# A change to a kernel

A Trainium2 kernel in Tile for eight cores. Each change is traced through the code before it is run; then its result is given, and at the end why.

## The inputs

From the reference program:

~~~python
kernel_name = 'mk_adj_preln_d1_adj_1024_3eb9f1'
~~~

The reference program's inputs, by name, type and shape, before any split over the cores:

~~~text
x: bfloat16 [128, 120, 1024]
adj: bfloat16 [120, 120]
L0_gnn_W1: bfloat16 [1024, 128]
L0_gnn_b1: bfloat16 [128]
L0_gnn_W2: bfloat16 [128, 1024]
L0_gnn_b2: bfloat16 [1024]
L0_gnn_g_w: bfloat16 [128, 120]
L0_gnn_g_b: bfloat16 [128]
L0_gnn_th_w: bfloat16 [128, 120]
L0_gnn_th_b: bfloat16 [128]
L0_gnn_ph_w: bfloat16 [128, 120]
L0_gnn_ph_b: bfloat16 [128]
L0_gnn_wo_w: bfloat16 [120, 128]
L0_gnn_wo_b: bfloat16 [120]
L0_gnn_bn_gamma: bfloat16 [120]
L0_gnn_bn_beta: bfloat16 [120]
L0_gnn_bn_mean: bfloat16 [120]
L0_gnn_bn_var: bfloat16 [120]
~~~

## The kernel

This version passes the check below. Parts that the changes do not touch are left out, as marked.

~~~python
from concourse import bass, mybir
from concourse.libnrt import PhysicalAddress, get_dma_mask_from_physical, logical_to_physical_core_id
F32 = mybir.dt.float32
BF = mybir.dt.bfloat16
I32 = mybir.dt.int32
Alu = mybir.AluOpType
Act = mybir.ActivationFunctionType
AX = mybir.AxisListType
N = 120
def input_shard_spec():
    return {"x": (("core_a", "core_b", "hbm"), None, None)}
CHK=(15,31,47,63,79,95,103,111)
def make_ident(nc,sb):
    idf=sb.tile([128,128],F32,name="idf")
    nc.gpsimd.memset(idf[:],0.0)
    nc.gpsimd.affine_select(out=idf[:],in_=idf[:],compare_op=Alu.not_equal,fill=1.0,base=0,pattern=[[-1,128]],channel_multiplier=1)
    idb=sb.tile([128,128],BF,name="idb")
    nc.vector.tensor_copy(idb[:],idf[:])
    return idf,idb
def make_HT(nc,sb,idf):
    HT=[sb.tile([N+2,N+5],F32,name=f"HT{i}") for i in range(3)]
    for t in HT:
        nc.gpsimd.memset(t[:,N:N+2],0.0)
        nc.gpsimd.tensor_copy(t[:,N+2:N+4],idf[:N+2,N:N+2])
    nc.gpsimd.tensor_copy(HT[0][:,N:N+1],idf[:N+2,0:1])
    return HT
def setup_M(nc,sb,ps,adj,idf,idb,H0):
    a16=sb.tile([N,N],BF,name="a16")
    nc.sync.dma_start(out=a16[:],in_=adj[:,:])
    ones=sb.tile([N,1],BF,name="ones16"); nc.vector.memset(ones[:],1.0)
    onesf=sb.tile([N,1],F32,name="onesf"); nc.vector.memset(onesf[:],1.0)
    pat=ps.tile([N,N],F32,name="pa",tag="py")
    nc.tensor.matmul(pat[:],lhsT=a16[:],rhs=idb[:N,:N],start=True,stop=False)
    nc.tensor.matmul(pat[:],lhsT=idb[:N,:N],rhs=a16[:],start=False,stop=True)
    As=sb.tile([N,N],F32,name="As")
    dg=sb.tile([N,1],F32,name="dg"); rs=sb.tile([N,1],F32,name="rs")
    nc.vector.tensor_scalar(As[:],pat[:],0.5,None,op0=Alu.mult)
    nc.vector.reduce_sum(rs[:],pat[:],axis=AX.X)
    ra=sb.tile([N,1],F32,name="ra")
    nc.vector.tensor_reduce(ra[:],pat[:],axis=AX.X,op=Alu.add,apply_absolute_value=True)
    tmp=sb.tile([N,N],F32,name="tmpd")
    nc.vector.tensor_mul(tmp[:],a16[:],idf[:N,:N])
    nc.vector.reduce_sum(dg[:],tmp[:],axis=AX.X)
    deg=sb.tile([N,1],F32,name="deg")
    nc.vector.tensor_sub(deg[:],rs[:],dg[:])
    sq=sb.tile([N,1],F32,name="sqd")
    nc.scalar.activation(sq[:],deg[:],Act.Sqrt)
    y=sb.tile([N,1],F32,name="yd")
    nc.vector.reciprocal(y[:],sq[:])
    t=sb.tile([N,1],F32,name="td")
    nc.vector.tensor_scalar(t[:],y[:],y[:],deg[:],op0=Alu.mult,op1=Alu.mult)
    nc.vector.tensor_scalar(t[:],t[:],-0.5,1.5,op0=Alu.mult,op1=Alu.add)
    di=sb.tile([N,1],F32,name="di")
    nc.vector.tensor_mul(di[:],t[:],y[:])
    B=sb.tile([N,N],F32,name="Bd")
    nc.vector.tensor_scalar(B[:],As[:],di[:],None,op0=Alu.mult)
    gb=sb.tile([N,1],F32,name="gb")
    nc.vector.tensor_scalar(gb[:],ra[:],di[:],di[:],op0=Alu.mult,op1=Alu.mult)
    pt=ps.tile([N,N],F32,name="pt",tag="prr")
    nc.tensor.transpose(pt[:],B[:],idf[:N,:N])
    pg=ps.tile([N,N],F32,name="pgb",tag="pT")
    nc.tensor.matmul(pg[:],lhsT=gb[:].to_broadcast([N,N]),rhs=idf[:N,:N],start=True,stop=True)
    M0=sb.tile([N,N],F32,name="M0")
    nc.vector.tensor_scalar(M0[:],pt[:],di[:],None,op0=Alu.mult)
    nc.vector.tensor_mul(tmp[:],M0[:],M0[:])
    nc.vector.reduce_sum(rs[:],tmp[:],axis=AX.X)
    pf=ps.tile([N,1],F32,name="pf",tag="py")
    nc.tensor.matmul(pf[:],lhsT=rs[:].to_broadcast([N,N]),rhs=onesf[:],start=True,stop=True)
    nc.scalar.activation(sq[:],pf[:],Act.Sqrt,scale=1.0/N)
    bound=sb.tile([N,1],F32,name="bound"); nc.vector.reduce_max(bound[:],pg[:],axis=AX.X)
    nc.vector.reciprocal(y[:],sq[:])
    scl=sb.tile([N,1],F32,name="scl"); nc.vector.tensor_copy(scl[:],y[:])
    nc.vector.tensor_scalar(H0,M0[:],y[:],None,op0=Alu.mult)
    nc.gpsimd.tensor_scalar(bound[:],bound[:],scl[:],0.5,op0=Alu.mult,op1=Alu.mult)
    return scl,bound
def lanczos(nc,sb,ps,HT,H0,idf,fill,mid,minor,after):
    V=nc.vector
    G=64
    RNp=sb.tile([N,G+N],F32,name="RN"); Yp=sb.tile([N,G+N],F32,name="Y")
    nc.gpsimd.memset(RNp[:,0:G],0.0); nc.gpsimd.memset(Yp[:,0:G],0.0)
    RN=RNp[:,G:G+N]; Y=Yp[:,G:G+N]
    TT=[sb.tile([G+4,2*N],F32,name=f"Tt{i}") for i in range(2)]
    for t in TT: nc.gpsimd.memset(t[:],0.0)
    PH=sb.tile([N,N],F32,name="PH"); IV=sb.tile([N,N],F32,name="IV")
    WT=sb.tile([N,N+1,4],F32,name="WT"); ZT=sb.tile([N,N,4],F32,name="ZT")
    U2=sb.tile([N,N+1,2],F32,name="U2")
    E2n=sb.tile([N,N],F32,name="E2n")
    T_=dict(ZT=ZT,E2n=E2n)
    SK=sb.tile([N,N],F32,name="SK"); T_['SK']=SK; nc.gpsimd.memset(SK[:],1.0)
# ... lines 90 to 92 left out
    Hps=ps.tile([N,N],F32,name="Hps")
    nc.tensor.matmul(Hps[:],lhsT=idf[:N,:N],rhs=H0,start=True,stop=False,skip_group_check=True)
    mh=sb.tile([N,1],F32,name="mh"); nc.gpsimd.memset(mh[:],-0.5)
    C=HT[0]; nt=0; Hn=[]; pend=[]; upd=None
    for k in range(N):
        a=k%2; b=1-a
        if k+2 in CHK:
            sq=sb.tile([N,1],F32,name="sqk",bufs=2)
            nc.gpsimd.tensor_tensor(sq[:],PH[:,k:k+1],mh[:],op=Alu.pow)
        r=C[:N,N+a:N+a+1]
        py=ps.tile([N+2,1],F32,name="py")
# ... lines 104 to 107 left out
        q=ps.tile([N,5],F32,name="q",bufs=2)
        nc.tensor.matmul(q[:],lhsT=yv.to_broadcast([N+2,N]),rhs=C[:,N:N+5],start=True,stop=True)
        sl=list(fill(k,RN,PH)) if fill else []
        def slot():
            if sl: sl.pop(0)()
# ... lines 113 to 129 left out
        if k<N-1:
            ju=sb.tile([N,2],F32,name="ju",bufs=2)
            nx=Cn[:N,N+b:N+b+1]
            us,ys=U2[:,k,:],yv[:N,:]
            if k in CHK:
                u3=sb.tile([N,3],F32,name="u3",bufs=2)
# ... lines 136 to 145 left out
        if k<N-1:
            jk=sb.tile([N,4],F32,name="jk",bufs=2)
            V.tensor_tensor(U2[:,k+1,a:a+1],Cn[:N,N+a:N+a+1],WT[:,k,a:a+1],op=Alu.mult)
            slot()
            P=PH[:,k+1:k+2]
            if k in CHK:
                P=sb.tile([N,1],F32,name="Pk",bufs=2)[:]
            V.tensor_tensor_reduce(jk[:],q[:,0:4],ZT[:,k,:],op0=Alu.mult,op1=Alu.add,scale=-1.0,scalar=q[:,4:5],accum_out=P)
            if k in CHK:
                V.tensor_scalar(PH[:,k+1:k+2],P,sq[:],sq[:],op0=Alu.mult,op1=Alu.mult)
                rs=sb.tile([N,1],F32,name="rsk",bufs=2)
# ... lines 157 to 161 left out
        if k%4==3 and k<=N-6:
            pT=ps.tile([G+4,2*N],F32,name="pT")
            nc.tensor.transpose(pT[:,0:N],RNp[:,k-3:k+1+G],idf[:N,:N])
            nc.tensor.transpose(pT[:,N:2*N],Yp[:,k-3:k+1+G],idf[:N,:N])
            T=TT[k//4%2]
# ... lines 167 to 169 left out
        C=Cn
    return RN,PH,T_
K=32;HN=60
def consts(nc,sb,pid):
    c={}
    V=nc.gpsimd
    gi=sb.tile([N,K],I32,name="gi"); V.iota(gi[:],pattern=[[1,K]],base=0,channel_multiplier=K-1)
    c['g']=sb.tile([N,K],F32,name="gf"); V.tensor_copy(c['g'][:],gi[:])
    r8=sb.tile([N,8],I32,name="r8"); V.iota(r8[:],pattern=[[1,8]],base=0,channel_multiplier=0)
    rf=sb.tile([N,8],F32,name="r8f"); V.tensor_copy(rf[:],r8[:])
    rk=sb.tile([N,1],F32,name="rk"); V.tensor_copy(rk[:],rf[:,bass.ds(pid,1)])
    c['RT']=sb.tile([N,2*K+1],F32,name="RTs")
# ... lines 182 to 185 left out
    ji=sb.tile([N,1],I32,name="ji"); nc.gpsimd.iota(ji[:],pattern=[[0,1]],base=N-2,channel_multiplier=-2)
    c['j2']=sb.tile([N,1],F32,name="jf"); nc.gpsimd.tensor_copy(c['j2'][:],ji[:])
    jt=sb.tile([N,N],I32,name="jti"); nc.gpsimd.iota(jt[:],pattern=[[-2,N]],base=N-2,channel_multiplier=0)
    c['jt']=sb.tile([N,N],BF,name="jtb"); nc.gpsimd.tensor_copy(c['jt'][:],jt[:])
    bd=sb.tile([N,N],F32,name="bdf"); nc.gpsimd.memset(bd[:],0.0)
    nc.gpsimd.affine_select(out=bd[:],in_=bd[:],compare_op=Alu.not_equal,fill=1.0,base=0,pattern=[[-1,N]],channel_multiplier=1)
    nc.gpsimd.affine_select(out=bd[:],in_=bd[:],compare_op=Alu.not_equal,fill=-1.0,base=-1,pattern=[[-1,N]],channel_multiplier=1)
    c['bd']=sb.tile([N,N],BF,name="bdb"); nc.gpsimd.tensor_copy(c['bd'][:],bd[:])
    c['ones']=sb.tile([N,1],BF,name="onesb"); nc.gpsimd.memset(c['ones'][:],1.0)
    return c
def tables(nc,sb,ZT,E2n):
    D=sb.tile([N,N],F32,name="D"); [nc.scalar.copy(D[:,a:N:2],ZT[:,a:N:2,a]) for a in (0,1)]
    E=sb.tile([N,N],F32,name="E"); nc.scalar.activation(E[:,0:N-1],E2n[:,0:N-1],Act.Sqrt,scale=-1.0)
    return D,E
class Sturm:
    G=5
    def __init__(self,nc,sb,pc,c,bound,idb):
        self.nc,self.sb,self.c,self.idb=nc,sb,c,idb
        g=nc.gpsimd
        self.h=sb.tile([N,1],F32,name="h"); g.tensor_scalar(self.h[:],bound[:],2.002/(N*(K-1)),None,op0=Alu.mult)
        self.b0=sb.tile([N,1],F32,name="b0"); g.tensor_scalar(self.b0[:],bound[:],-1.001,None,op0=Alu.mult)
        self.h8=sb.tile([N,1],F32,name="h8"); g.tensor_scalar(self.h8[:],self.h[:],0.125,None,op0=Alu.mult)
        self.L=sb.tile([N,K],F32,name="L"); g.tensor_scalar(self.L[:],c['g'][:],self.h[:],self.b0[:],op0=Alu.mult,op1=Alu.add)
        self.PT=sb.tile([N,N,K],F32,name="PT"); self.S=sb.tile([N,N+1,K],BF,name="ST"); self.X=sb.tile([N,N,K],BF,name="XT")
        g.memset(self.PT[:,0,:],1.0); g.memset(self.S[:,0,:],1.0)
        self.pc=pc
        self.prev=None; self.cur=self.PT[:,0,:]
    def row(self,i):
        return self.PT[:,i,:] if i<N else self.c['RT'][:,K:2*K]
    def step(self,i,ZT,E2n,SK,chk):
        V=self.nc.vector; sb=self.sb
        d=ZT[:,i,i%2:i%2+1]; out=self.row(i+1); cur,prev=self.cur,self.prev
        self.prev,self.cur=cur,out
        if i==0:
            return [lambda: V.tensor_scalar(out,self.L[:],d,None,op0=Alu.subtract)]
        a=sb.tile([N,K],F32,name="at",bufs=2)
        def first():
            V.scalar_tensor_tensor(a[:],self.L[:],d,cur,op0=Alu.subtract,op1=Alu.mult)
            if chk: V.tensor_scalar(E2n[:,i-1:i],E2n[:,i-1:i],SK[:,i-1:i],SK[:,i-1:i],op0=Alu.mult,op1=Alu.mult)
        def second():
            V.scalar_tensor_tensor(out,prev,E2n[:,i-1:i],a[:],op0=Alu.mult,op1=Alu.add)
        return [first,second]
    def rescale(self):
        nc,sb=self.nc,self.sb; g=nc.gpsimd
        u=sb.tile([N,K],F32,name="ru",bufs=2); v=sb.tile([N,K],F32,name="rv",bufs=2)
        nc.scalar.activation(u[:],self.cur,Act.Abs); nc.scalar.activation(v[:],self.prev,Act.Abs)
        g.tensor_tensor(u[:],u[:],v[:],op=Alu.add)
        r=sb.tile([N,K],F32,name="rr",bufs=2)
        def inv(): nc.vector.reciprocal(r[:],u[:])
        def scale():
            a=sb.tile([N,K],F32,name="ra",bufs=2); b=sb.tile([N,K],F32,name="rb",bufs=2)
            nc.vector.tensor_tensor(a[:],self.cur,r[:],op=Alu.mult); nc.vector.tensor_tensor(b[:],self.prev,r[:],op=Alu.mult)
            self.cur,self.prev=a[:],b[:]
        return inv,scale
    def sign(self,a,b):
        if b==N+1:
            self.nc.scalar.activation(self.S[:,N,:],self.row(N),Act.Sign); b=N
        if a<b: self.nc.scalar.activation(self.S[:,a:b,:],self.PT[:,a:b,:],Act.Sign)
    def prod(self,a,b,e):
        e.tensor_tensor(self.X[:,a:b,:],self.S[:,a:b,:],self.S[:,a+1:b+1,:],op=Alu.mult)
    def count(self,a,b):
        self.nc.tensor.matmul(self.pc[:,0:(b-a)*K],lhsT=self.idb[:N,:N],rhs=self.X[:,a:b,:].rearrange("p a k -> p (a k)"),start=a==0,stop=b==N)
    def end(self):
        nc=self.nc
        nc.vector.reduce_sum(self.c['RT'][:,0:K],self.pc[:].rearrange("p (a k) -> p k a",k=K),axis=AX.X)
def eigvals(nc,sb,ps,c,st,between,swap):
    RT=c['RT']; h8,b0=st.h8,st.b0
    c0=sb.tile([N,N],BF,name="c0"); nc.vector.tensor_tensor(c0[:],RT[:,0:1].to_broadcast([N,N]),c['jt'][:],op=Alu.is_le)
    po=ps.tile([N,N],F32,name="poh",tag="py")
    nc.tensor.matmul(po[:],lhsT=c['bd'][:],rhs=c0[:],start=True,stop=True)
    oh=sb.tile([N,N],F32,name="ohs"); nc.vector.tensor_copy(oh[:],po[:])
    pr_=ps.tile([N,2*K+1],F32,name="prow",tag="py")
    nc.tensor.matmul(pr_[:],lhsT=oh[:],rhs=RT[:],start=True,stop=True)
    MY=c['MY']
    ci=sb.tile([N,K],F32,name="cin"); nc.vector.tensor_scalar(ci[:],pr_[:,0:K],c['j2'][:],None,op0=Alu.is_le)
    d=sb.tile([N,K-1],F32,name="cd"); nc.vector.tensor_tensor(d[:],ci[:,0:K-1],ci[:,1:K],op=Alu.subtract)
    ct=sb.tile([N,1],F32,name="ctn"); nc.vector.reduce_sum(ct[:],ci[:],axis=AX.X)
    jd=sb.tile([N,2,K-1],F32,name="jd")
    for e in range(2):
        nc.vector.tensor_tensor_reduce(jd[:,e,:],d[:],pr_[:,K+e:2*K-1+e],op0=Alu.mult,op1=Alu.add,scale=1.0,scalar=0.0,accum_out=MY[:,1+e:2+e])
    nc.vector.scalar_tensor_tensor(MY[:,0:1],ct[:],8.0,pr_[:,2*K:2*K+1],op0=Alu.mult,op1=Alu.add)
    EV=swap(MY)
    between()
    gx=sb.tile([N,1],F32,name="gx"); nc.vector.tensor_reduce(gx[:],EV[:,:,0],axis=AX.X,op=Alu.max)
    gn=sb.tile([N,1],F32,name="gn"); nc.vector.tensor_reduce(gn[:],EV[:,:,0],axis=AX.X,op=Alu.min)
    m=sb.tile([N,2,8],F32,name="evm")
    nc.vector.scalar_tensor_tensor(m[:,0,:],EV[:,:,0],gx[:],EV[:,:,1],op0=Alu.is_equal,op1=Alu.mult)
    nc.vector.scalar_tensor_tensor(m[:,1,:],EV[:,:,0],gn[:],EV[:,:,2],op0=Alu.is_equal,op1=Alu.mult)
    f=sb.tile([N,2],F32,name="evf"); nc.vector.tensor_reduce(f[:],m[:],axis=AX.X,op=Alu.add,apply_absolute_value=True)
    s=sb.tile([N,1],F32,name="evs"); nc.vector.scalar_tensor_tensor(s[:],f[:,0:1],1e-37,f[:,1:2],op0=Alu.add,op1=Alu.add)
    nc.vector.reciprocal(s[:],s[:])
    nc.vector.scalar_tensor_tensor(s[:],f[:,0:1],s[:],gx[:],op0=Alu.mult,op1=Alu.add)
    lam=sb.tile([N,1],F32,name="lam")
    nc.vector.tensor_scalar(lam[:],s[:],h8[:],b0[:],op0=Alu.mult,op1=Alu.add)
    return lam
NS=8;SL=15
class LuSigns:
    def __init__(self,nc,sb,ps,idf,DELB,n=60):
        self.a=(nc,sb,ps,DELB,n); self.j=0
        self.PF=sb.tile([N,n],F32,name="luPT"); nc.gpsimd.tensor_copy(self.PF[:],idf[:N,:n]); self.PT=self.PF[:n,:]
    def solve(self,RN,PH):
        nc,sb,ps,DELB,n=self.a; PT=self.PT; j=self.j
        sq=sb.tile([N,1],F32,name="lusq",bufs=2); nc.scalar.activation(sq[:],PH[:,j:j+1],Act.Sqrt)
        q=sb.tile([N,1],F32,name="luq",bufs=2); nc.gpsimd.tensor_tensor(q[:],RN[:,j:j+1],sq[:],op=Alu.mult)
        y=ps.tile([N,n],F32,name="luy",tag="lu")
        nc.tensor.matmul(y[:,j:n],lhsT=q[:].to_broadcast([N,N]),rhs=self.PF[:,j:n],start=True,stop=True)
        self.y=y
    def update(self):
        for f in self.parts(): f()
    def parts(self):
        nc,sb,ps,DELB,n=self.a; PT=self.PT; j=self.j; self.j+=1; y=self.y
        s2=sb.tile([N,1],F32,name="lus2",bufs=2)
        pv=sb.tile([n,1],F32,name="lupv",bufs=2)
        def first():
            nc.vector.tensor_scalar(s2[:],y[:,j:j+1],0.0,2.0,op0=Alu.is_ge,op1=Alu.mult)
            if j in (14,29,59):
                d=(14,29,59).index(j)
                nc.gpsimd.tensor_scalar(DELB[:,d:d+1],s2[:],-1.0,1.0,op0=Alu.mult,op1=Alu.add)
        def second():
            nc.vector.scalar_tensor_tensor(pv[:],s2[:n,:],-1.0,y[:n,j:j+1],op0=Alu.add,op1=Alu.add)
        def third():
            ys=sb.tile([n,n],F32,name="luys",bufs=2); nc.scalar.copy(ys[:,j+1:n],y[:n,j+1:n])
            rp=sb.tile([n,1],F32,name="lurp",bufs=2); nc.vector.reciprocal(rp[:],pv[:])
            l=sb.tile([n,1],F32,name="lul",bufs=2); nc.gpsimd.tensor_tensor(l[:],PT[:,j:j+1],rp[:],op=Alu.mult)
            u=sb.tile([n,n],F32,name="luu",bufs=2); nc.gpsimd.tensor_tensor(u[:,j+1:n],ys[:,j+1:n],l[:].to_broadcast([n,n-1-j]),op=Alu.mult)
            nc.gpsimd.tensor_tensor(PT[:,j+1:n],PT[:,j+1:n],u[:,j+1:n],op=Alu.subtract)
        return [first] if j==n-1 else [first,second,third]
def xconsts(nc,sb):
    c={}
    ii=sb.tile([N,N],I32,name="xii"); nc.gpsimd.iota(ii[:],pattern=[[1,N]],base=0,channel_multiplier=0)
    c['i']=sb.tile([N,N],F32,name="xif"); nc.gpsimd.tensor_copy(c['i'][:],ii[:])
    c['bw']=sb.tile([N,3,NS],F32,name="xbw"); nc.gpsimd.memset(c['bw'][:],0.0)
    nc.gpsimd.memset(c['bw'][:,0,0:4],1.0)
    for a in (0,1,4,5): nc.gpsimd.memset(c['bw'][:,1,a:a+1],1.0)
    for a in (0,2,4,6): nc.gpsimd.memset(c['bw'][:,2,a:a+1],1.0)
    return c
CUT=[[60]*8,[30,30,30,30,90,90,90,90],[15,15,45,45,75,75,105,105]]
def vprep(nc,sb,E2n,E):
    V=nc.vector; G_=nc.gpsimd; A=nc.scalar
    p={}
    rE=sb.tile([N,N+1],F32,name="rE"); p['rE']=rE
    G_.memset(rE[:],1.0)
    V.reciprocal(rE[:,1:N],E[:,0:N-1])
    Ep=sb.tile([N,N+1],F32,name="Ep"); G_.memset(Ep[:],0.0); A.copy(Ep[:,1:N],E[:,0:N-1])
    CM=sb.tile([N,2,N],F32,name="CM"); p['CM']=CM
    G_.tensor_tensor(CM[:,0,:],Ep[:,0:N],rE[:,1:N+1],op=Alu.mult)
    G_.tensor_tensor(CM[:,1,:],Ep[:,N:0:-1],rE[:,N-1::-1],op=Alu.mult)
    FB=sb.tile([N,2,2,NS,SL+2],F32,name="FBw"); p['FB']=FB
    G_.memset(FB[:,:,0,:,0:1],0.0); G_.memset(FB[:,:,0,:,1:2],1.0)
    G_.memset(FB[:,:,1,:,0:1],1.0); G_.memset(FB[:,:,1,:,1:2],0.0)
    e2s=sb.tile([N,3,NS],F32,name="e2s")
    for L in range(3):
        q=0
        while q<NS:
            w_=1
            while q+w_<NS and CUT[L][q+w_]==CUT[L][q]: w_+=1
            m=CUT[L][q]; G_.tensor_copy(e2s[:,L,q:q+w_],E2n[:,m-1:m].to_broadcast([N,w_])); q+=w_
    p['e2s']=e2s
    XX=sb.tile([N,2,NS,2,4],F32,name="XX"); LL=sb.tile([N,2,NS,4],F32,name="LL"); p['XX']=XX; p['LL']=LL
    G_.memset(LL[:],0.0); G_.memset(XX[:],1.0); G_.memset(XX[:,:,0,0,:],0.0)
    return p
def vectors(nc,sb,ps,xc,D,vp,lam,DELB,scl,idf,early):
    V=nc.vector; G_=nc.gpsimd; A=nc.scalar
    tt=lambda o,a,b,op,e=V: e.tensor_tensor(o,a,b,op=op)
    rE,CM,FB,XX,LL=(vp[n] for n in ('rE','CM','FB','XX','LL'))
    ld=sb.tile([N,N],F32,name="xld"); V.tensor_scalar(ld[:],D[:],-1.0,lam[:],op0=Alu.mult,op1=Alu.add)
    CA=sb.tile([N,2,N],F32,name="CA")
    tt(CA[:,0,:],ld[:],rE[:,1:N+1],Alu.mult); tt(CA[:,1,:],ld[:,N-1::-1],rE[:,N-1::-1],Alu.mult)
    lE=sb.tile([N,3,NS],F32,name="lE"); A.activation(lE[:],vp['e2s'][:],Act.Ln,scale=-2.0)
    def co(Tb,t,d):
        return Tb[:,d,:].rearrange("p (s t) -> p s t",t=SL)[:,:,t].unsqueeze(1).to_broadcast([N,2,NS])
    for t in range(SL):
        a=[sb.tile([N,2,NS],F32,name=f"xa{d}",bufs=2) for d in range(2)]; m=[sb.tile([N,2,NS],F32,name=f"xm{d}",bufs=2) for d in range(2)]
# ... lines 359 to 363 left out
    for s in range(1,NS):
        n=nlev(s); c=s-1
        u=[sb.tile([N,2,2,4],F32,name=f"su{r}",bufs=2) for r in range(2)]
        for so in range(2):
            tt(u[so][:,:,:,0:n],XX[:,:,c,1-so,0:n].unsqueeze(2).to_broadcast([N,2,2,n]),FB[:,:,so,c,SL:SL+2].unsqueeze(3).to_broadcast([N,2,2,n]),Alu.mult)
        o=sb.tile([N,2,2,4],F32,name="so",bufs=2); tt(o[:,:,:,0:n],u[0][:,:,:,0:n],u[1][:,:,:,0:n],Alu.add)
        q=sb.tile([N,2,4],F32,name="sq",bufs=2); q2=sb.tile([N,2,4],F32,name="sr",bufs=2); lg=sb.tile([N,2,4],F32,name="sl",bufs=2)
# ... lines 371 to 376 left out
    P=sb.tile([N,2,NS,SL],F32,name="Pv"); Q=sb.tile([N,2,NS,SL],F32,name="Qv")
# ... lines 378 to 381 left out
    ab=sb.tile([N,2,N],F32,name="abv"); Pf=P[:].rearrange("p d s t -> p d (s t)")
    V.scalar_tensor_tensor(ab[:],Pf,-1.0,Pf,op0=Alu.mult,op1=Alu.max)
    V.tensor_scalar(ab[:],ab[:],1e-18,1e18,op0=Alu.max,op1=Alu.min)
    l=sb.tile([N,2,N],F32,name="lnv"); A.activation(l[:],ab[:],Act.Ln)
    LS=sb.tile([N,NS],F32,name="LS"); tt(LS[:],LL[:,0,:,0],LL[:,1,NS-1::-1,0],Alu.add)
    w=sb.tile([N,N],F32,name="wsel"); tt(w[:],l[:,0,:],l[:,1,N-1::-1],Alu.add)
    w3=w[:].rearrange("p (s t) -> p s t",t=SL); tt(w3,w3,LS[:].unsqueeze(2).to_broadcast([N,NS,SL]),Alu.add)
    wm=sb.tile([N,1],F32,name="wmax"); V.reduce_max(wm[:],w[:],axis=AX.X)
    oh=sb.tile([N,2,N],F32,name="oh")
    V.tensor_scalar(oh[:,0,:],w[:],wm[:],None,op0=Alu.is_ge); V.tensor_scalar(oh[:,1,:],w[:,N-1::-1],wm[:],None,op0=Alu.is_ge)
    oh4=oh[:].rearrange("p d (s t) -> p d s t",t=SL)
    T0=sb.tile([N,2,NS,SL],F32,name="wk0"); T1=sb.tile([N,2,NS,SL],F32,name="wk1")
    tt(T1[:],FB[:,:,1,:,1:SL+1],oh4,Alu.mult,G_)
    OH2=sb.tile([N,2,NS],F32,name="OHs"); V.reduce_sum(OH2[:],oh4,axis=AX.X)
    tt(T0[:],FB[:,:,0,:,1:SL+1],oh4,Alu.mult)
    kt=sb.tile([N,N],F32,name="kt")
    tt(kt[:],oh[:,0,:],xc['i'][:],Alu.mult,G_)
    t2=sb.tile([N,2,8,NS],F32,name="xk2")
    tt(t2[:],XX[:].rearrange("p d s r l -> p d (r l) s"),OH2[:].unsqueeze(2).to_broadcast([N,2,8,NS]),Alu.mult)
    t3=sb.tile([N,2,4,NS],F32,name="lk3"); tt(t3[:],LL[:].rearrange("p d s l -> p d l s"),OH2[:].unsqueeze(2).to_broadcast([N,2,4,NS]),Alu.mult)
    fk=sb.tile([N,2,2],F32,name="fk")
    V.reduce_sum(fk[:,0,:],T0[:].rearrange("p d s t -> p d (s t)"),axis=AX.X)
    xk=sb.tile([N,2,2,4],F32,name="xkk"); V.reduce_sum(xk[:].rearrange("p d r l -> p d (r l)"),t2[:],axis=AX.X)
    lk=sb.tile([N,2,4],F32,name="lkk"); V.reduce_sum(lk[:],t3[:],axis=AX.X)
    V.reduce_sum(fk[:,1,:],T1[:].rearrange("p d s t -> p d (s t)"),axis=AX.X)
    va=sb.tile([N,2,4],F32,name="vka"); vk=sb.tile([N,2,4],F32,name="vk")
# ... lines 408 to 410 left out
    ex=sb.tile([N,2,NS],F32,name="exv"); tt(ex[:],LL[:,:,:,0],lk[:,:,0:1].to_broadcast([N,2,NS]),Alu.subtract)
    V.tensor_scalar(ex[:],ex[:],30.0,None,op0=Alu.min)
    A.activation(ex[:],ex[:],Act.Exp)
    rv=sb.tile([N,2],F32,name="rvv"); V.reciprocal(rv[:],vk[:,:,0])
    ey=sb.tile([N,2,NS],F32,name="eyv"); tt(ey[:],ex[:],rv[:].unsqueeze(2).to_broadcast([N,2,NS]),Alu.mult)
    zp=sb.tile([N,2,NS,SL],F32,name="zp"); tt(zp[:],P[:],ey[:].unsqueeze(3).to_broadcast([N,2,NS,SL]),Alu.mult)
    kx=sb.tile([N,1],F32,name="kx"); V.reduce_sum(kx[:],kt[:],axis=AX.X)
    le=sb.tile([N,N],F32,name="le"); V.tensor_scalar(le[:],xc['i'][:],kx[:],None,op0=Alu.is_le)
    zq=zp[:].rearrange("p d s t -> p d (s t)")
    z=sb.tile([N,N],F32,name="z"); t=sb.tile([N,N],F32,name="zt")
    zb=zq[:,1,N-1::-1]
    tt(t[:],zq[:,0,:],zb,Alu.subtract); tt(t[:],t[:],le[:],Alu.mult); tt(z[:],t[:],zb,Alu.add)
    sq=sb.tile([N,N],F32,name="zsq"); ssq=sb.tile([N,1],F32,name="ssq")
    tt(sq[:],z[:],z[:],Alu.mult); V.reduce_sum(ssq[:],sq[:],axis=AX.X)
    sg=sb.tile([N,2,4],F32,name="sgk"); V.tensor_scalar(sg[:],vk[:],0.0,2.0,op0=Alu.is_ge,op1=Alu.mult); V.tensor_scalar(sg[:],sg[:],-1.0,None,op0=Alu.add)
    av=sb.tile([N,2,4],F32,name="avk"); V.scalar_tensor_tensor(av[:],vk[:],-1.0,vk[:],op0=Alu.mult,op1=Alu.max); V.tensor_scalar(av[:],av[:],1e-18,1e18,op0=Alu.max,op1=Alu.min)
    ll=sb.tile([N,2,4],F32,name="llk"); A.activation(ll[:],av[:],Act.Ln); tt(ll[:],ll[:],lk[:],Alu.add)
    OH=OH2[:,0,:]
    V8=sb.tile([N,3,NS],F32,name="V8"); U8=sb.tile([N,3,NS],F32,name="U8")
    vb=sb.tile([N,NS,4],F32,name="vvb"); vf=sb.tile([N,NS,4],F32,name="vvf")
# ... lines 431 to 442 left out
    def selk(a,nm):
        t=sb.tile([N,3,NS],F32,name="sk"+nm); tt(t[:],a,OH.unsqueeze(1).to_broadcast([N,3,NS]),Alu.mult)
        o=sb.tile([N,3],F32,name="so_"+nm); V.reduce_sum(o[:],t[:],axis=AX.X); return o
    v=selk(V8[:],"v"); le_=selk(lE[:],"e"); bw=selk(xc['bw'][:],"w")
    def mix(b,f,nm):
        d=sb.tile([N,3],F32,name="mx"+nm); tt(d[:],b,f,Alu.subtract); tt(d[:],d[:],bw[:],Alu.mult); tt(d[:],d[:],f,Alu.add); return d
    sgk=mix(sg[:,1,0:3],sg[:,0,0:3],"s"); lnk=mix(ll[:,1,1:4],ll[:,0,1:4],"l")
    sv=sb.tile([N,4],F32,name="sv")
# ... lines 451 to 453 left out
    lss=sb.tile([N,1],F32,name="lss"); A.activation(lss[:],ssq[:],Act.Ln)
    lmn=ps.tile([N,1],F32,name="lmn",tag="pg")
    nc.tensor.matmul(lmn[:],lhsT=lam[:].to_broadcast([N,N]),rhs=idf[:N,N-1:N],start=True,stop=True)
    tl=sb.tile([N,1],F32,name="tl"); tt(tl[:],scl[:],lmn[:],Alu.subtract)
    A.activation(tl[:],tl[:],Act.Ln,scale=8.0*2.0**-24)
    V.scalar_tensor_tensor(tl[:],lss[:],0.5,tl[:],op0=Alu.mult,op1=Alu.add)
    df=sb.tile([N,3],F32,name="df"); V.scalar_tensor_tensor(df[:],le_[:],0.5,lnk[:],op0=Alu.mult,op1=Alu.subtract)
    V.tensor_scalar(df[:],df[:],tl[:],None,op0=Alu.is_le)
    sig=sv[:,3:4]
    for L in (2,1,0):
        d=sb.tile([N,1],F32,name=f"sg{L}"); tt(d[:],sig,sv[:,L:L+1],Alu.subtract)
        V.scalar_tensor_tensor(d[:],d[:],df[:,L:L+1],sv[:,L:L+1],op0=Alu.mult,op1=Alu.add); sig=d[:]
    rn=sb.tile([N,1],F32,name="rn"); A.activation(rn[:],ssq[:],Act.Sqrt); V.reciprocal(rn[:],rn[:])
    V.tensor_mul(rn[:],rn[:],sig)
    ST=sb.tile([N,N],F32,name="STv"); V.tensor_scalar(ST[:],z[:],rn[:],None,op0=Alu.mult)
    return ST,df,sv
D=1024;HID=128;M=512
PB={'f':2,'t':2,'a':2,'y':2}
def weights(nc,sb,ps,ins,idf,idb):
    w={}
    p=lambda n: ins['L0_gnn_'+n]
    w['W1']=sb.tile([128,8,HID],BF,name="W1"); nc.sync.dma_start(out=w['W1'][:],in_=p('W1')[:,:].rearrange("(c p) h -> p c h",p=128))
    w['W2']=sb.tile([HID,D],BF,name="W2"); nc.sync.dma_start(out=w['W2'][:],in_=p('W2')[:,:])
    b2=sb.tile([N,D],BF,name="b2"); nc.sync.dma_start(out=b2[:],in_=p('b2')[:].unsqueeze(0).to_broadcast([N,D])); w['b2']=b2
    col=sb.tile([128,8],BF,name="wcol")
    nc.gpsimd.memset(col[:],0.0)
    for i,n in enumerate(('b1','wo_b','bn_mean','bn_var','bn_gamma','bn_beta')):
        t=p(n); k=t.shape[0]
        nc.sync.dma_start(out=col[0:k,i:i+1],in_=t[:].unsqueeze(1))
    cf=sb.tile([128,8],F32,name="wcolf"); nc.gpsimd.tensor_copy(cf[:],col[:])
    w['b1']=cf[:,0:1]
    for n in ('g','ph','th'):
        a=sb.tile([128,122],BF,name="wa"+n); nc.gpsimd.memset(a[:],0.0)
        nc.sync.dma_start(out=a[:,0:N],in_=p(n+'_w')[:,:]); nc.sync.dma_start(out=a[:,N:N+1],in_=p(n+'_b')[:].unsqueeze(1))
        if n=='th': w['th']=a; continue
        pt=ps.tile([122,128],BF,name="pwt",tag="plu"); nc.tensor.transpose(pt[:],a[:],idb[:])
        o=sb.tile([122,128],BF,name="wT"+n); nc.vector.tensor_copy(o[:],pt[:]); w[n]=o
    wo=sb.tile([N,HID],BF,name="wo"); nc.sync.dma_start(out=wo[:],in_=p('wo_w')[:,:])
    s=sb.tile([N,4],F32,name="bns")
    nc.vector.tensor_scalar(s[:,0:1],cf[:N,3:4],1e-5,None,op0=Alu.add)
    nc.scalar.activation(s[:,1:2],s[:,0:1],Act.Sqrt)
    nc.vector.reciprocal(s[:,0:1],s[:,1:2])
    nc.vector.tensor_mul(s[:,1:2],s[:,0:1],cf[:N,4:5])
    nc.vector.tensor_sub(s[:,2:3],cf[:N,1:2],cf[:N,2:3])
    nc.vector.scalar_tensor_tensor(s[:,3:4],s[:,2:3],s[:,1:2],cf[:N,5:6],op0=Alu.mult,op1=Alu.add)
    w['wos']=sb.tile([N,HID],F32,name="wos"); nc.vector.tensor_scalar(w['wos'][:],wo[:],s[:,1:2],None,op0=Alu.mult)
    w['ic']=sb.tile([N,N+1],F32,name="ic"); nc.vector.tensor_copy(w['ic'][:,0:N],idf[:N,0:N]); nc.vector.tensor_copy(w['ic'][:,N:N+1],s[:,3:4])
    return w
def uweights(nc,sb,ps,w,U,UT,idf):
    w['U']=sb.tile([N,N],BF,name="Ub"); nc.vector.tensor_copy(w['U'][:],U[:])
    iut=sb.tile([N,N],F32,name="iut"); nc.vector.tensor_add(iut[:],UT[:],idf[:N,:N])
    pa=ps.tile([N+1,N],F32,name="piu",tag="a"); nc.tensor.matmul(pa[:],lhsT=w['ic'][:],rhs=iut[:],start=True,stop=True)
    w['IUT']=sb.tile([N+1,N],BF,name="IUT"); nc.vector.tensor_copy(w['IUT'][:],pa[:])
    pb=ps.tile([HID,N],F32,name="pwo",tag="a"); nc.tensor.matmul(pb[:],lhsT=w['wos'][:],rhs=iut[:],start=True,stop=True)
    w['WOT']=sb.tile([HID,N],BF,name="WOT"); nc.vector.tensor_copy(w['WOT'][:],pb[:])
class Pre:
    def __init__(self,nc,sb,x,xs,gate):
        self.a=(nc,sb,x,xs,gate)
        self.h=[sb.tile([128,D],BF,name=f"lnh{i}") for i in range(3)]
        for h in self.h: gate(nc.gpsimd.memset(h[96:128,:],0.0))
        self.st={}
    def load(self,b):
        nc,sb,x,xs,gate=self.a
        nc.sync.dma_start(out=xs[:,b,:],in_=x[b,:,:])
        self.st[b]=sb.tile([N,10],F32,name="lnst",bufs=4)
    def sums(self,b,i):
        nc,sb,x,xs,gate=self.a
        st=self.st[b]; c=512*i
        junk=sb.tile([N,512],BF,name="lnj",bufs=2)
        gate(nc.scalar.activation(junk[:],xs[:,b,c:c+512],Act.Copy,accum_out=st[:,8*i:8*i+1]))
        junk=sb.tile([N,512],BF,name="lnj",bufs=2)
        gate(nc.scalar.activation(junk[:],xs[:,b,c:c+512],Act.Square,accum_out=st[:,8*i+1:8*i+2]))
    def stats(self,b):
        nc,sb,x,xs,gate=self.a
        st=self.st[b]; g=nc.gpsimd
        g.tensor_tensor(st[:,0:2],st[:,0:2],st[:,8:10],op=Alu.add)
        g.tensor_scalar(st[:,2:3],st[:,0:1],-1.0/D,None,op0=Alu.mult)
        g.tensor_tensor(st[:,3:4],st[:,2:3],st[:,2:3],op=Alu.mult)
        g.tensor_scalar(st[:,4:5],st[:,1:2],1.0/D,1e-5,op0=Alu.mult,op1=Alu.add)
        g.tensor_tensor(st[:,4:5],st[:,4:5],st[:,3:4],op=Alu.subtract)
        nc.scalar.activation(st[:,5:6],st[:,4:5],Act.Sqrt)
    def inv(self,b):
        nc,sb,x,xs,gate=self.a
        st=self.st[b]
        nc.vector.reciprocal(st[:,6:7],st[:,5:6])
        nc.gpsimd.tensor_tensor(st[:,7:8],st[:,2:3],st[:,6:7],op=Alu.mult)
    def relu(self,b):
        nc,sb,x,xs,gate=self.a
        st=self.st.pop(b); h=self.h[b%3]
        for c in (0,512): gate(nc.scalar.activation(h[0:N,c:c+512],xs[:,b,c:c+512],Act.Relu,bias=st[:,7:8],scale=st[:,6:7]))
        hT=sb.tile([128,8,128],BF,name="hT",bufs=3)
        nc.sync.dma_start_transpose(out=hT[:],in_=h[:])
        return hT
def pre_proj(nc,ps,w,hT,hw):
    box=[]
    def half(a):
        if a==0: box.append(ps.tile([N,HID],F32,name="phw",tag="plu"))
        ph=box[0]
        for c in range(a,a+4): nc.tensor.matmul(ph[:],lhsT=hT[:,c,0:N],rhs=w['W1'][:,c,:],start=c==0,stop=c==7)
        if a==4: nc.scalar.copy(hw,ph[:])
    return [lambda: half(0),lambda: half(4)]
class Post:
    def __init__(self,nc,sb,ps,w,idf,idb,nbuf=4):
        self.a=(nc,sb,ps,w,idf,idb); self.nbuf=nbuf
        self.X=[];self.K=[];self.G=[]
        for i in range(nbuf):
            X=sb.tile([122,D],BF,name=f"Xa{i}"); nc.gpsimd.memset(X[:],1.0); self.X.append(X)
            K=sb.tile([122,M],BF,name=f"Ka{i}"); nc.gpsimd.memset(K[:],-1.0); self.K.append(K)
            G=sb.tile([128,4,N+1],BF,name=f"Ga{i}"); nc.gpsimd.memset(G[:],1.0); self.G.append(G)
    def bufs(self,b):
        return (q[b%self.nbuf] for q in (self.X,self.K,self.G))
    def h1(self,b,hw):
        nc,sb,ps,w,idf,idb=self.a
        p1=ps.tile([HID,N],F32,name="ph1",tag="a"); nc.tensor.matmul(p1[:],lhsT=hw,rhs=w['U'][:],start=True,stop=True)
        self.H=sb.tile([HID,N],BF,name="h1T",bufs=2); nc.scalar.activation(self.H[:],p1[:],Act.Relu,bias=w['b1'])
        self.xr=sb.tile([N,D],BF,name="Xraw",bufs=2)
    def x(self,b,c):
        nc,sb,ps,w,idf,idb=self.a
        X,K,G=self.bufs(b)
        px=ps.tile([N,512],F32,name="px",tag="a")
        nc.tensor.matmul(px[:],lhsT=self.H[:],rhs=w['W2'][:,c:c+512],start=True,stop=True)
        if b==0:
            nc.vector.tensor_tensor(X[:N,c:c+512],px[:],w['b2'][:,c:c+512],op=Alu.add)
            return
        nc.scalar.copy(self.xr[:,c:c+512],px[:])
        nc.gpsimd.tensor_tensor(X[:N,c:c+512],self.xr[:,c:c+512],w['b2'][:,c:c+512],op=Alu.add)
    def conv(self,b,n,c):
        nc,sb,ps,w,idf,idb=self.a
        X,K,G=self.bufs(b)
        if c==0: self.pool[n]=sb.tile([128,M],BF,name="po"+n,bufs=2)
        pp=ps.tile([128,512],F32,name="pp",tag="a")
        nc.tensor.matmul(pp[:],lhsT=w[n][:N+1,:],rhs=X[:N+1,c:c+512],start=True,stop=True)
        nc.vector.reduce_max(self.pool[n][:,c//2:c//2+256],pp[:].rearrange("p (m t) -> p m t",t=2),axis=AX.X)
    def k(self,b):
        nc,sb,ps,w,idf,idb=self.a
        X,K,G=self.bufs(b)
        pk=ps.tile([N+1,M],F32,name="pk",tag="a"); nc.tensor.matmul(pk[:],lhsT=w['th'][:,0:N+1],rhs=self.pool['ph'][:],start=True,stop=True)
        nc.scalar.copy(K[:N+1,:],pk[:])
    def gw(self,b):
        nc,sb,ps,w,idf,idb=self.a
        X,K,G=self.bufs(b)
        pg=ps.tile([128,4,N],F32,name="pgw",tag="a")
        for c in range(4): nc.tensor.matmul(pg[:,c,:],lhsT=self.pool['g'][:,c*128:(c+1)*128],rhs=w['WOT'][:],start=True,stop=True)
        nc.scalar.copy(G[:,:,0:N],pg[:])
    def f(self,b,c):
        nc,sb,ps,w,idf,idb=self.a
        X,K,G=self.bufs(b)
        if c==0: self.mx=sb.tile([128,8],F32,name="mx",bufs=2)
        pf=ps.tile([128,M],F32,name="pf",tag="f")
        nc.tensor.matmul(pf[:],lhsT=X[:N+1,c*128:(c+1)*128],rhs=K[:N+1,:],start=True,stop=True)
        nc.vector.reduce_max(self.mx[:,c:c+1],pf[:],axis=AX.X)
    def mxt(self,b):
        nc,sb,ps,w,idf,idb=self.a
        X,K,G=self.bufs(b)
        pm=ps.tile([8,128],F32,name="pm",tag="f"); nc.tensor.transpose(pm[:],self.mx[:],idf[:])
        mr=sb.tile([8,128],BF,name="mr",bufs=2); nc.vector.tensor_copy(mr[:],pm[:])
        nc.sync.dma_start(out=X[N+1:N+2,:],in_=mr[:])
        return mr
    def t(self,b,k):
        nc,sb,ps,w,idf,idb=self.a
        X,K,G=self.bufs(b)
        i,c=512*(k//4),k%4
        if k==0: self.P[b]=sb.tile([128,4,D],BF,name="P",bufs=2)
        pf=ps.tile([128,512],F32,name="pft",tag="t")
        nc.tensor.matmul(pf[:],lhsT=K[:,c*128:(c+1)*128],rhs=X[:,i:i+512],start=True,stop=True)
        nc.scalar.activation(self.P[b][:,c,i:i+512],pf[:],Act.Exp)
    def y(self,b,hf,js=(0,1,2,3)):
        nc,sb,ps,w,idf,idb=self.a;V=nc.vector
        X,K,G=self.bufs(b);P=self.P[b]
        if hf==0 and 0 in js:
            self.Yn=sb.tile([128,8,N],BF,name="Yn",bufs=2); self.rd=sb.tile([128,8],F32,name="rd",bufs=2)
            self.o32=sb.tile([N,D],F32,name="o32",bufs=2); self.o=sb.tile([N,D],BF,name="ob",bufs=3)
        if 0 in js: self.py=ps.tile([128,4,N+1],F32,name="pyy",tag="y")
        py=self.py
# ... lines 628 to 634 left out
    def out(self,b,c,xs):
        nc,sb,ps,w,idf,idb=self.a
        X,K,G=self.bufs(b)
        po=ps.tile([N,512],F32,name="pout",tag="y")
# ... lines 639 to 641 left out
        if b>=self.nb-2:
            if c==0: self.oh=[sb.tile([N,512],BF,name=f"oh{h}",bufs=2) for h in range(2)]
# ... lines 644 to 647 left out
    def run(self,nb,xs,hw,store,gather):
        self.pool={}; self.P={}; self.nb=nb
        def h1(b):
            if b<nb: self.h1(b,hw[:,b,:])
        def x(b,c):
            if b<nb: self.x(b,c)
# ... lines 654 to 656 left out
        for b in range(nb+1):
            F=b<nb; B=b>=1; H=b+1<nb
# ... lines 659 to 689 left out
def chip_of(arm):
    me = arm.logical % 8
    node = arm.node_id_4 & 1
    phys = [logical_to_physical_core_id(arm.logical - me + r, node, trn_type="TRN2") for r in range(8)]
    assert phys[me] == arm.pa.phys
    return me, phys
def kernel(tc, ins, outs):
# ... lines 697 to 701 left out
    NL = nb - 3
    land = nc.dram_tensor("land", [7, NL, N, D], BF)
    def depend(one, other, reason):
        kind = mybir.DependencyClass.NoSync if one.ins.engine == other.ins.engine else mybir.DependencyClass.Sync
        info = mybir.DependencyInfo(kind, mybir.DependencyReason.DATA)
        tc.add_manual_dep(one.ins, other.ins.name, info, reason=reason)
    def early(other):
        depend(nc.vector.engine_nop(), other, "wait ahead of the recurrence")
    with tc.sbuf_pool(name="main", bufs=1) as mb:
        idf, idb = make_ident(nc, mb)
        xs = mb.tile([N, nb, D], BF, name="xs")
        hw = mb.tile([N, nb, HID], BF, name="hw")
        Us = mb.tile([N, N], F32, name="Us")
        UTs = mb.tile([N, N], F32, name="UTs")
        with tc.sbuf_pool(name="prep", bufs=1) as sp, tc.psum_pool(name="pps", bufs=1) as pp, tc.sbuf_pool(name="sb0", bufs=1) as sb0:
            xc = xconsts(nc, sb0)
            with tc.sbuf_pool(name="sbe", bufs=1) as sb:
                c = consts(nc, sb, pid)
                c['MY'] = sb0.tile([N, 3], F32, name='MY')
                EV = sb0.tile([N, 8, 3], F32, name='EV')
                with tc.psum_pool(name="ps", bufs=1) as ps:
                    HT = make_HT(nc, sb0, idf)
                    H0 = HT[0][:N, 0:N]
                    scl, bound = setup_M(nc, sb0, ps, ins["adj"], idf, idb, H0)
                    w = weights(nc, mb, pp, ins, idf, idb)
                    todo = []
                    pre = []
                    last = []
                    def gate(one):
                        depend(one, last[-1], "long work between the chain's")
                    def after(k, upd):
                        last.append(upd)
                        if k == 0:
                            pre.append(Pre(nc, sp, x, xs, gate))
                        if k % 2 == 0:
                            return
                        b, p = divmod(k // 2, 3)
                        if p < 2 and b < nb:
                            if p == 0:
                                pre[0].load(b)
                            pre[0].sums(b, p)
                        elif p == 2:
                            if b < nb:
                                pre[0].stats(b)
                            if 1 <= b <= nb:
                                todo.append((k + 10, pre_proj(nc, pp, w, pre[0].relu(b - 1), hw[:, b - 1, :])))
                    DELB = sb0.tile([N, 3], F32, name="DELB")
                    lu = LuSigns(nc, sb0, pp, idf, DELB)
                    st = Sturm(nc, sb, ps.tile([N, 5 * K], F32, name="pc", tag="prr"), c, bound, idb)
                    def minors(k, T):
                        i = k - 1
                        if i < 0:
                            return []
                        if i % 30 == 5 and i > 30:
                            scales[1]()
                        do = st.step(i, T["ZT"], T["E2n"], T["SK"], i - 1 in CHK)
                        if i % 30 == 3 and i > 30:
                            do.append(scales[0])
                        if i % 5 == 2 and i > 6:
                            do.append(lambda: st.prod(i - 7, i - 2, nc.vector))
                        return do
                    def signs(k):
                        i = k - 1
                        if i < 0:
                            return
                        if i in (30, 60, 90):
                            scales[:] = st.rescale()
                        if i % 5 == 4:
                            st.sign(i - 3, i + 2)
                        if i % 5 == 4 and i > 8:
                            st.count(i - 9, i - 4)
                    scales = []
                    def mid(k, RN, PH):
                        if k >= 4 and k % 2 == 0:
                            lu.solve(RN, PH)
                    def fill(k, RN, PH):
                        late = []
                        signs(k - 1)
                        if k >= 4 and k % 2 == 0:
                            late += lu.parts()
                        if k % 6 == 1 and 0 <= k // 6 - 1 < nb:
                            late.append(lambda: pre[0].inv(k // 6 - 1))
                        behind = sum(1 for t in todo if t[0] + 8 <= k)
                        if (k % 4 == 2 or k % 4 == 1 and behind) and todo and todo[0][0] <= k:
                            todo[0][1].pop(0)()
                            if not todo[0][1]:
                                todo.pop(0)
                        return late
                    with tc.manual_schedule(engines={mybir.EngineType.PE, mybir.EngineType.DVE}):
                        RN, PH, T = lanczos(nc, sb0, ps, HT, H0, idf, fill, mid, minors, after)
                    assert not todo
                    while lu.j < 60:
                        lu.solve(RN, PH)
                        lu.update()
                    with tc.collective(replica_groups=[list(range(8))], shared_outs=[EV[:]], sems=1) as cc:
                        def swap(my):
                            n = cc.remote_dma_broadcast_einops(EV[:], my[:], remote_sem=cc.sems[0], repeat="R p f -> S p R f")
                            cc.wait_inc(cc.sems[0], n, acquire=[EV[:]])
                            return EV
                        vp = {}
                        def between():
                            Dd, E = tables(nc, sb0, T["ZT"], T["E2n"])
                            vp.update(vprep(nc, sb0, T["E2n"], E), D=Dd)
                        with tc.manual_schedule(engines={mybir.EngineType.Pool, mybir.EngineType.DVE}):
                            for part in st.step(N - 1, T["ZT"], T["E2n"], T["SK"], N - 2 in CHK):
                                part()
                            st.sign(N - 4, N + 1)
                            st.prod(N - 5, N, nc.vector)
                            st.count(N - 10, N - 5)
                            st.count(N - 5, N)
                            st.end()
                            lam0 = eigvals(nc, sb, ps, c, st, between, swap)
                    lam = sb0.tile([N, 1], F32, name="lamk")
                    nc.vector.tensor_copy(lam[:], lam0[:])
            with tc.sbuf_pool(name="sb2", bufs=1) as sb, tc.psum_pool(name="ps3", bufs=1) as ps:
                ST, df, sv = vectors(nc, sb, ps, xc, vp['D'], vp, lam, DELB, scl, idf, early)
                rs = sb.tile([N, N], F32, name="rsQ")
                nc.scalar.activation(rs[:], PH[:], Act.Sqrt)
                Q = sb.tile([N, N], F32, name="Qn")
                nc.vector.tensor_mul(Q[:], RN, rs[:])
                ptq = ps.tile([N, N], F32, name="ptq")
                nc.tensor.transpose(ptq[:], Q[:], idf[:N, :N])
                QT = sb.tile([N, N], F32, name="QT")
                nc.vector.tensor_copy(QT[:], ptq[:])
                pts = ps.tile([N, N], F32, name="pts")
                nc.tensor.transpose(pts[:], ST[:], idf[:N, :N])
                S = sb.tile([N, N], F32, name="Ss")
                nc.vector.tensor_copy(S[:], pts[:])
                pu = ps.tile([N, N], F32, name="pu")
                nc.tensor.matmul(pu[:], lhsT=QT[:], rhs=S[:], start=True, stop=True)
                nc.vector.tensor_copy(Us[:], pu[:])
                pu2 = ps.tile([N, N], F32, name="pu2")
                nc.tensor.matmul(pu2[:], lhsT=S[:], rhs=QT[:], start=True, stop=True)
                nc.vector.tensor_copy(UTs[:], pu2[:])
        with tc.sbuf_pool(name="post", bufs=1) as sb, tc.psum_pool(name="psb", bufs=1) as ps_:
            near = {b: sb.tile([N, 7, D], BF, name=f"near{b}") for b in range(NL, nb - 2)}
            half = [sb.tile([N, 7, D // 2], BF, name=f"half{h}") for h in range(4)]
            class Banks:
                def tile(self, shape, dt, name, tag, bufs=None):
                    return ps_.tile(shape, dt, name=name, tag=tag, bufs=PB[tag])
# ... lines 842 to 844 left out
            with tc.collective(replica_groups=[list(range(8))], shared_outs=[land[:, :, :, :]] + [t[:] for t in (*near.values(), *half)], sems=nb + 2) as cc:
                tick = sb.tile([1, 1], BF, name="tick")
                dst = out[nb:, :, :].rearrange("(r b) n d -> r b n d", r=7)
                def arms(send=None, take=()):
                    for arm in tc.SwitchCoreId([mybir.EngineType.Pool], n=256):
# ... lines 850 to 858 left out
                        if me == 0:
                            if send is not None and send[2] == 0:
                                cc.wait_entry_barrier(synchronizes=[land[:, :, :, :]])
                            for s, part, to in take:
                                n = sum(bin(q).count("1") for q in masks[1:])
                                cc.wait_inc(cc.sems[s], n, acquire=[part])
                                nc.gpsimd.dma_start(out=to, in_=part)
                def taking(b):
                    if b < NL:
                        part = land[:, b : b + 1, :, :]
                        return [(b, part, dst[:, b : b + 1, :, :])]
                    to = dst[:, b, :, :].rearrange("r n d -> n r d")
                    if b < nb - 2:
                        return [(b, near[b][:], to)]
                    e = 2 * (b - nb + 2)
                    return [(nb - 2 + e + h, half[e + h][:], to[:, :, h * 512 : h * 512 + 512]) for h in range(2)]
                def store(b, o, c=None):
                    if c is None:
                        nc.sync.dma_start(out=out[b, :, :], in_=o[:])
                        arms((lambda r: land[r, b, :, :] if b < NL else near[b][:, r, :], o[:], b))
                    else:
                        h = c // 512
                        e = 2 * (b - nb + 2) + h
                        nc.sync.dma_start(out=out[b, :, c : c + 512], in_=o[h][:])
                        arms((lambda r: half[e][:, r, :], o[h][:], nb - 2 + e))
                def gather(b, mr):
                    if mr is not None:
                        nc.gpsimd.tensor_copy(tick[:], mr[0:1, 0:1])
                    if b >= 2:
                        arms(take=taking(b - 2))
# ... lines 889 to 892 left out
~~~

## The check

Each version is built for the chip and then run in the instruction-level simulator with its race detector on. The run must end, and the outputs must be finite and agree with the reference within bounds. A version can fail by a data race, a semaphore race, a deadlock, NaN or inf, wrong values, a read of memory that it has not written, or a refusal by the build. The simulator fills memory that was never written with NaN and refuses most reads of bytes that still belong to an earlier tile. Tile gives a tile its slot at its first write; tiles of one tag take their slots in the order in which the code first writes them, while other ready work may be reordered; a deadlock over slots is found when the kernel is built. The race detector takes semaphore waits and drains, with what follows from them, as order. Queue order serves between TensorE's matmuls and transposes, except in the row-tile case below; on another engine it does not order a compute instruction's write after an earlier compute instruction's read, whatever the distance. It also counts as data races, when nothing orders them, two engines on one PSUM bank and 32-partition quadrant, reads included; two matmuls from different row tiles of one tiling mode into one bank and quadrant; and two Pool instructions in which different Q7 cores both read or both write the same 16 partitions, the cores being counted from each operand's start partition. A wait on an engine's compute instruction covers its earlier compute instructions. Most reads of SBUF or PSUM bytes last written under another tensor's name are refused, padding included.

## Change 1, to the kernel above

~~~diff
--- before.py
+++ after.py
@@ -1,3 +1,4 @@
+from contextlib import ExitStack
 from concourse import bass, mybir
 from concourse.libnrt import PhysicalAddress, get_dma_mask_from_physical, logical_to_physical_core_id
 F32 = mybir.dt.float32
@@ -507,9 +508,9 @@
     pb=ps.tile([HID,N],F32,name="pwo",tag="a"); nc.tensor.matmul(pb[:],lhsT=w['wos'][:],rhs=iut[:],start=True,stop=True)
     w['WOT']=sb.tile([HID,N],BF,name="WOT"); nc.vector.tensor_copy(w['WOT'][:],pb[:])
 class Pre:
-    def __init__(self,nc,sb,x,xs,gate):
+    def __init__(self,nc,sb,x,xs,hs,gate):
         self.a=(nc,sb,x,xs,gate)
-        self.h=[sb.tile([128,D],BF,name=f"lnh{i}") for i in range(3)]
+        self.h=hs
         for h in self.h: gate(nc.gpsimd.memset(h[96:128,:],0.0))
         self.st={}
     def load(self,b):
@@ -724,6 +725,10 @@
                     H0 = HT[0][:N, 0:N]
                     scl, bound = setup_M(nc, sb0, ps, ins["adj"], idf, idb, H0)
                     w = weights(nc, mb, pp, ins, idf, idb)
+                    meet = ExitStack()
+                    cc = meet.enter_context(tc.collective(replica_groups=[list(range(8))], shared_outs=[EV[:]], sems=1))
+                    hs = [sp.tile([128, D], BF, name=f"lnh{i}") for i in range(3)]
+                    cc.wait_entry_barrier(synchronizes=[h[:] for h in hs])
                     todo = []
                     pre = []
                     last = []
@@ -732,7 +737,7 @@
                     def after(k, upd):
                         last.append(upd)
                         if k == 0:
-                            pre.append(Pre(nc, sp, x, xs, gate))
+                            pre.append(Pre(nc, sp, x, xs, hs, gate))
                         if k % 2 == 0:
                             return
                         b, p = divmod(k // 2, 3)
@@ -793,24 +798,24 @@
                     while lu.j < 60:
                         lu.solve(RN, PH)
                         lu.update()
-                    with tc.collective(replica_groups=[list(range(8))], shared_outs=[EV[:]], sems=1) as cc:
-                        def swap(my):
-                            n = cc.remote_dma_broadcast_einops(EV[:], my[:], remote_sem=cc.sems[0], repeat="R p f -> S p R f")
-                            cc.wait_inc(cc.sems[0], n, acquire=[EV[:]])
-                            return EV
-                        vp = {}
-                        def between():
-                            Dd, E = tables(nc, sb0, T["ZT"], T["E2n"])
-                            vp.update(vprep(nc, sb0, T["E2n"], E), D=Dd)
-                        with tc.manual_schedule(engines={mybir.EngineType.Pool, mybir.EngineType.DVE}):
-                            for part in st.step(N - 1, T["ZT"], T["E2n"], T["SK"], N - 2 in CHK):
-                                part()
-                            st.sign(N - 4, N + 1)
-                            st.prod(N - 5, N, nc.vector)
-                            st.count(N - 10, N - 5)
-                            st.count(N - 5, N)
-                            st.end()
-                            lam0 = eigvals(nc, sb, ps, c, st, between, swap)
+                    def swap(my):
+                        n = cc.remote_dma_broadcast_einops(EV[:], my[:], remote_sem=cc.sems[0], repeat="R p f -> S p R f")
+                        cc.wait_inc(cc.sems[0], n, acquire=[EV[:]])
+                        return EV
+                    vp = {}
+                    def between():
+                        Dd, E = tables(nc, sb0, T["ZT"], T["E2n"])
+                        vp.update(vprep(nc, sb0, T["E2n"], E), D=Dd)
+                    with tc.manual_schedule(engines={mybir.EngineType.Pool, mybir.EngineType.DVE}):
+                        for part in st.step(N - 1, T["ZT"], T["E2n"], T["SK"], N - 2 in CHK):
+                            part()
+                        st.sign(N - 4, N + 1)
+                        st.prod(N - 5, N, nc.vector)
+                        st.count(N - 10, N - 5)
+                        st.count(N - 5, N)
+                        st.end()
+                        lam0 = eigvals(nc, sb, ps, c, st, between, swap)
+                    meet.close()
                     lam = sb0.tile([N, 1], F32, name="lamk")
                     nc.vector.tensor_copy(lam[:], lam0[:])
             with tc.sbuf_pool(name="sb2", bufs=1) as sb, tc.psum_pool(name="ps3", bufs=1) as ps:
~~~

### Trace

1. The diff, hunk by hunk.
 - An import of `ExitStack`.
 - `Pre.__init__` takes `hs`, and `self.h=hs` replaces three `sb.tile([128,D],BF,name=f"lnh{i}")`. The memsets stay.
 - After `weights`, the collective over `EV` with `sems=1` is entered through `meet`. The three `lnh` tiles are made from `sp`, and `cc.wait_entry_barrier(synchronizes=[h[:] for h in hs])` is added.
 - `after` passes `hs`.
 - The old `with tc.collective` is removed, its body is dedented, and `meet.close()` follows `eigvals`.

2. Names. `Pre(nc, sp, x, xs, hs, gate)` matches `(self,nc,sb,x,xs,hs,gate)`. `load`, `sums`, `stats`, `inv` and `relu` still unpack five items from `self.a`, which still holds five. `cc` is rebound by the second `with tc.collective(...) as cc`. `swap` looks `cc` up when called, inside `eigvals`, which precedes that line, so it gets the first object. `arms` runs after the rebinding and gets the second. The names bind correctly.

3. Space. The tiles were made in `sp` under `lnh0..2` and still are: 3 × 1024 × 2 = 6144 bytes per partition, before and after. `EV` was already in `sb0` before the change. No growth.

4. Who writes `lnh` before its first read? `gpsimd.memset(h[96:128,:],0.0)` writes partitions 96 to 127, and `relu` writes `h[0:N,...]`, partitions 0 to 119, in two column halves. `dma_start_transpose(out=hT[:],in_=h[:])` reads all 128. For b=0, `relu(0)` comes when b in `after` is 1 and p is 2, i.e. k//2=5, k=11; the memsets are traced at k=0. For b=3 the slot `h[0]` is rewritten only in 0:120, and the pad keeps its zeros. The union covers the tile. The memset's 32 partitions from 96 overlap the Relu's 96 to 119, which is the same tile and a tracked write after write.

5. Does the barrier itself read `lnh` before anything wrote it? `synchronizes` is used in the printed second collective with `land`, a DRAM tensor that nothing local has written at that point. That use shows an ordering mark on the named memory, not a fetch of its contents. Taken as an ordering write, it gives each `lnh` its slot and puts the memsets and Relus behind it. Whether a tile outside `shared_outs` is accepted there is not shown; this stays a small risk of a refusal.

6. Can the barrier hang? The ready signal of each core is bound to `EV` being free. `EV` is a one-slot tile in `sb0` with no earlier tile of its tag and no local access before the broadcast. All eight cores run this line unconditionally, outside any `SwitchCoreId` arm. Every core therefore signals without needing a peer's data, and every wait is met. The memset is gated by `depend(one, last[-1], ...)`, which makes it wait for the k=0 DVE update. That update does not read `lnh`, so barrier → memset → Relu → transpose closes no loop in the printed lines.

7. Slots around the new position. The `lnh` tags have one slot each and one tile each, so no release is awaited. `hT` keeps `bufs=3`; its readers are the PE matmuls in `pre_proj`, drained through `todo`. The order of first writes within each tag is unchanged.

8. Does the broadcast still follow the entry barrier? `synchronizes` names only `lnh`, not `EV`, and `remote_dma_broadcast_einops` takes `EV[:]` and `my[:]`. Suppose it relies wholly on the earlier wait. The chain is: barrier → memset and Relu of `lnh` → transpose → `hT` → the `pre_proj` matmuls on PE. `assert not todo` shows that all of these are traced inside `lanczos`, with PE in manual order. Later on PE come `st.count(N-5,N)` and the `prow` matmul. The Trainium skill states that matmuls start and complete in program order. `pr_` then feeds `MY`, and the broadcast reads `MY`. So the send is behind the wait even without naming `EV`.

9. Semaphore race over the arrival semaphore? `cc.sems[0]` has one `wait_inc` for the full count `n`, and one broadcast per core feeds it, as before. A fast peer may now deliver while this core is still in the recurrence. The increments then wait in the semaphore, and nothing else waits on it or clears it in between in the printed lines. If the broadcast also waits for the entry by itself, as it must have in the old code, where no explicit wait stood, it either reuses the wait already made or would count it twice. The second collective calls the wait explicitly only in the arm `me == 0`, and the first relied on the send. Not provable here.

10. Data race on `EV` through early arrival? The first local reads are `EV[:,:,0]` in `gx`, after `wait_inc(..., acquire=[EV[:]])`. No printed line writes `EV` locally. `sb0` stays open past `meet.close()`, so its bytes belong to no other tile while a peer may write them.

11. The removed block: its entry moves. Entry goes early; the exit stays after `eigvals`, before `lam` and before `ps` and `sbe` close. `meet.close()` leaves the collective where the `with` did. Both `manual_schedule` contexts nest inside it and close first, so nesting order is sound.

12. Transposes against remote writes. The Trainium skill warns that crossbar transposes in flight with remote writes can hang the DMA rings. The ready signals received are now ahead of the transposes through `lnh`. By step 8 each core's own send follows its own transposes. A fast peer's broadcast, though, may reach a slower core still transposing. For a cycle, each core must both send and receive during a transpose, and a core's own data send never overlaps its transposes. The cycle over data writes cannot close.

13. Weighing. No space, name, coverage or ordering fault stands. The riskiest new access is the early barrier on `lnh` standing in for an entry wait at `EV`. The line that closes it is `assert not todo`, through the PE order to `MY`. What remains is builder behaviour: `synchronizes` on tiles that are not shared, and transposes inside an open collective. The forecast is a pass, with a refusal by the build as the chief alternative.

Verdict before the run: it passes the check (chance of passing: 64 in 100).

### Result

The version failed with a data race.

~~~text
   bass_rust.RaceCondition: Serialization hazard on a cycle of SEngines: remote DMAs cross links from each SEngine to the next, all can be in flight at once, and on at least one SEngine one of them (A) ends, writing SBUF while a crossbar transpose of its destination core can be in flight, and the next (B) starts while a transpose of its sender can. Only the links on the cycle are listed, as kind (chip's routing id, SEngine)>(chip's routing id, SEngine).
   core 3 > core 0: I-4820 (complete once core 0's semaphore $101 >= 4) over Rmtv (0, 3)>(0, 2); A: transpose I-2537 (complete once core 0's semaphore $123 >= 96)
   core 0 > core 2: I-290 (complete once core 2's semaphore $255 >= 6) over Rmtv (0, 2)>(0, 3); B: transpose I-2537 (complete once core 0's semaphore $123 >= 96)
~~~

## Trying a fix

Each message line names one remote write. I-4820 on core 3 is likely its broadcast, writing EV in core 0's SBUF; I-290 on core 0 is likely its early ready signal to core 2. The early entry set this off: ready signals now precede the recurrence, so core 3 may send while slow core 0 still runs transpose I-2537. The barrier on lnh waits only for signals that core 0 receives; it does not show that core 0's signal landed on core 2. Step 12 counted data writes only, but the cycle (0, 3)>(0, 2)>(0, 3) closes through that signal. A repair can keep arrivals during transposes out of SBUF or delay entry. The first keeps the early entry: land the values in DRAM, then load EV after the arrival count.

~~~diff
--- before.py
+++ after.py
@@ -721,4 +721,5 @@
                 c['MY'] = sb0.tile([N, 3], F32, name='MY')
                 EV = sb0.tile([N, 8, 3], F32, name='EV')
+                evl = nc.dram_tensor("evl", [N, 8, 3], F32)
                 with tc.psum_pool(name="ps", bufs=1) as ps:
                     HT = make_HT(nc, sb0, idf)
@@ -727,5 +728,5 @@
                     w = weights(nc, mb, pp, ins, idf, idb)
                     meet = ExitStack()
-                    cc = meet.enter_context(tc.collective(replica_groups=[list(range(8))], shared_outs=[EV[:]], sems=1))
+                    cc = meet.enter_context(tc.collective(replica_groups=[list(range(8))], shared_outs=[evl[:, :, :]], sems=1))
                     hs = [sp.tile([128, D], BF, name=f"lnh{i}") for i in range(3)]
                     cc.wait_entry_barrier(synchronizes=[h[:] for h in hs])
@@ -800,6 +801,7 @@
                         lu.update()
                     def swap(my):
-                        n = cc.remote_dma_broadcast_einops(EV[:], my[:], remote_sem=cc.sems[0], repeat="R p f -> S p R f")
-                        cc.wait_inc(cc.sems[0], n, acquire=[EV[:]])
+                        n = cc.remote_dma_broadcast_einops(evl[:, :, :], my[:], remote_sem=cc.sems[0], repeat="R p f -> S p R f")
+                        cc.wait_inc(cc.sems[0], n, acquire=[evl[:, :, :]])
+                        nc.sync.dma_start(out=EV[:], in_=evl[:, :, :])
                         return EV
                     vp = {}
~~~

The SEngine cycle needs an arrival that writes SBUF during a transpose; a write into HBM counts only as its semaphore write, so A disappears. A cycle of cores stays open: signals arrive before a core's transposes and its data leaves after them. EV is loaded behind the full count, and SBUF use is unchanged. The new risk is whether the broadcast helper takes a plain DRAM destination and source in SBUF; a refusal by the build is the chief alternative. Chance of passing: 66 in 100.

The patched version passed the check.

The pass confirms that, with the arrivals out of SBUF, the detector finds no cycle and that the broadcast accepts `evl` in DRAM; the patched version was not run on a chip. The patch cures the fault under the skill's condition: early entry and early signals stay, and a peer may still send during the transposes, but into HBM. It gives up the direct landing in `EV`, adding a DRAM tensor and a local load.

## Why change 1 failed

The deciding rule is the SEngine cycle on the Trainium skill's page "Debugging Trainium Hangs". Semaphore-only writes count as links, and on a closed cycle one SEngine suffices if it receives a write into SBUF while the receiving core transposes and sends one out while the sending core transposes. A remote DMA into HBM counts as the semaphore write that ends it.

In the first kernel the collective was entered only after `lanczos`, behind the traced transposes.

A chip is exposed too: the page describes a hard DMA hang on trn2, though it calls the condition a working model. This timing was not run.

The trace in hindsight. Step 12 found the right hazard and closed it wrongly. It said "The ready signals received are now ahead of the transposes" and never asked when a core's own signals leave. It then said "each core must both send and receive during a transpose" and concluded "The cycle over data writes cannot close". That is a test for the cycle of cores, with signals left out.

Before the run, the printed lines showed `synchronizes` naming only `lnh`, with nothing that shows the outgoing signals landed before `relu`'s transpose. `EV` was an SBUF tile, and step 12 itself granted that a fast peer's broadcast may reach a slower core still transposing. The patched version changes only where that broadcast lands, and loads `EV` from there.

Step 8's chain is sound, but it orders only the core's own broadcast behind its own transposes. The patched version still needs that order to keep the cycle of cores open. Step 13 then took `assert not todo` as closing the riskiest access, though it says nothing about the sent signals. Its opening claim that no "ordering fault stands" was therefore false.

To carry over. When a change opens a collective before code that runs crossbar transposes, check the signals each core sends as well as those it receives, and test both cycles on the skill's page: cores and SEngines, with semaphore-only writes counted and with each landing place, SBUF or HBM, noted.
